# A change to a kernel

A Trainium2 kernel in raw Bass. Each change is traced through the code before it is run; then its result is given, and at the end why.

## The inputs

From the reference program:

~~~python
kernel_name = 'mk_prb_d1_jaxref_r2_1632b0'
~~~

The reference program's inputs, by name, type and shape:

~~~text
L0_attn_x: float32 [8, 1024, 512]
L0_attn_wq: float32 [512, 16, 32]
L0_attn_wk: float32 [512, 16, 32]
L0_attn_wv: float32 [512, 16, 32]
L0_attn_wo: float32 [512, 512]
L0_attn_omega: float32 [128, 32]
L0_attn_ln1_g: float32 [512]
L0_attn_ln1_b: float32 [512]
L0_attn_w1: float32 [512, 2048]
L0_attn_b1: float32 [2048]
L0_attn_w2: float32 [2048, 512]
L0_attn_b2: float32 [512]
L0_attn_ln2_g: float32 [512]
L0_attn_ln2_b: float32 [512]
L0_ffn_W_r: float32 [512, 512]
L0_ffn_W_k: float32 [512, 512]
L0_ffn_W_v: float32 [512, 512]
L0_ffn_mu_r: float32 [512]
L0_ffn_mu_k: float32 [512]
~~~

## The kernel

This version passes the check below. Parts that the changes do not touch are left out, as marked.

~~~python
import concourse.bass as bass
from concourse import mybir
from collections import namedtuple
from contextlib import ExitStack, nullcontext
FP32 = mybir.dt.float32
FP32R = mybir.dt.float32r
ALU = mybir.AluOpType
ACT = mybir.ActivationFunctionType
AX = mybir.AxisListType
P = 128
D = 512
H = 16
KD = D // H
M = 128
FF = 2048
NC = D // P
HC = P // KD
FC = FF // P
KW = KD + 2
TG = 2
GT = TG * P
W = D
KB = 1024
SBUF_START, SBUF_END = 16512, 229344
ATTEND = (("wk_hi", 8192), ("wk_lo", 8192), ("wr_hi", 8192), ("wr_lo", 8192), ("mix0_hi", 4096), ("mix0_lo", 4096),
# ... lines 26 to 33 left out
ATTEND_LATE = (("sq", 128), ("top", 128), ("below", 128), ("den", 128), ("rden", 128), ("mask", 32), ("n1_stats", 64),
               ("n1_mv", 32), ("n1_base", 32), ("n1_negmean", 32), ("n1_power", 32), ("n1_rstd", 32), ("n1_shift", 32),
               ("gain", 2048), ("offset", 2048), ("y_turned", 4096))
FFN_ALONE = (("hid0", 2048), ("hid1", 2048), ("bias2", 2048), ("gain2", 2048), ("offset2", 2048), ("bias1", 64),
             ("n2_stats", 64), ("n2_base", 32), ("n2_negmean", 32), ("n2_power", 32), ("n2_rstd", 32), ("n2_shift", 32))
FFN_LATE = (("t3_2_lo", 1024), ("t3_3_hi", 1024), ("t3_3_lo", 1024), ("t3_4_hi", 1024),
            ("t3_4_lo", 1024), ("t3_5_hi", 1024), ("t3_5_lo", 1024), ("t3_6_hi", 1024), ("t3_6_lo", 1024),
            ("t3_7_lo", 1024), ("hs", 2048))
FFN_OVER = (("wa0_hi", "wk_hi", 0), ("wa0_lo", "wk_hi", 4096), ("wb0_hi", "wk_hi", 8192), ("wb0_lo", "wk_hi", 12288),
# ... lines 43 to 58 left out
KEYS_OVER = (("wk_hi", "wk_hi", 0), ("wk_lo", "wk_lo", 0), ("wq_hi", "wr_hi", 0), ("wq_lo", "wr_lo", 0),
# ... lines 60 to 67 left out
SHARED = (("wk_hi", (P, NC, D), FP32R), ("wk_lo", (P, NC, D), FP32R), ("wr_hi", (P, NC, D), FP32R),
# ... lines 69 to 75 left out
KEYS_LATE = (("z_sum", 8192), ("z_all", 8192), ("kv_out", 2176), ("fold_rows", 128), ("z_turned", 2048), ("z_rows", 256), ("floor", 512), ("om4", 512),
             ("sq", 128), ("top", 128), ("below", 128), ("n0_stats", 64), ("n0_mv", 32), ("n0_base", 32),
             ("n0_negmean", 32), ("n0_power", 32), ("n0_rstd", 32), ("n0_shift", 32))
USCALE = float(KD) ** -0.25
FLOOR = 1e-6 * float(M) ** 0.5
EPS0, EPS1 = 1e-5, 1e-6
TERMS = ((0, 0), (0, 1), (1, 0))
class Scope:
    def __init__(self, nc, name, places=None, shared=()):
        self.nc, self.name, self.places, self.shared, self.sems = nc, name, places, shared, []
    def sbuf_tensor(self, name, shape, dt):
        if name in self.shared:
            return nullcontext(self.shared[name])
        if self.places is None:
            return self.nc.sbuf_tensor(self.name + name, shape, dt)
        return nullcontext(self.nc.alloc_sbuf_tensor_at(self.name + name, shape, dt, offset=self.places[name]))
    def psum_tensor(self, name, shape, dt):
        return self.nc.psum_tensor(self.name + name, shape, dt)
    def sem(self, name):
        self.sems.append(self.nc.alloc_semaphore(self.name + name))
        return self.sems[-1]
def end_of(nc, *scopes):
    nc.all_engine_barrier()
    nc.clear_and_free_semaphores([s for scope in scopes for s in scope.sems])
    nc.all_engine_barrier()
Early = namedtuple("Early", "scope q_loaded x_loaded mu_loaded carried diff_ready mix_full mix_hi mix_ready sums_stored")
Programs = namedtuple("Programs", "sync gpsimd scalar vector tensor scope")
def lay_out(at, *tensors):
    places = {}
    for name, size in tensors:
        places[name] = at
        at += size
    assert at <= SBUF_END
    return places, at
def tile_of(cols, t):
    return cols.rearrange("p (n t) -> p t n", t=TG)[:, t]
def load_turned(sp, dst, src, loaded):
    for b in range(HC):
        sp.dma_start(dst[b * KD:(b + 1) * KD, :, :].rearrange("p c (a n) -> p c a n", a=HC),
                     src.rearrange("(a i) (c b) n -> b i c a n", a=HC, b=HC)[b]).then_inc(loaded, 16)
class Bank:
    def __init__(self, mem, ctx, name):
        self.t = ctx.enter_context(mem.psum_tensor(name, [P, W], FP32))
        self.full = mem.sem(name + "_full")
        self.free = mem.sem(name + "_free")
BankAt = namedtuple("BankAt", "t")
class Pair:
    def __init__(self, mem, ctx, name, shape):
        self.hi = ctx.enter_context(mem.sbuf_tensor(name + "_hi", shape, FP32R))
        self.lo = ctx.enter_context(mem.sbuf_tensor(name + "_lo", shape, FP32R))
    def __getitem__(self, key):
        return (self.hi[key], self.lo[key])
def f32(ap):
    return ap.bitcast(FP32)
def wait(eng, sem, value):
    if isinstance(value, int) and value <= 0:
        return
    eng.wait_ge(sem, value)
def wait_alone(eng, sem, value, passed):
    wait(eng, sem, value)
    eng.sem_inc(passed, 1)
def product(pe, out, stationary, moving, start, stop):
    for n, (a, b) in enumerate(TERMS):
        last = pe.matmul(out, stationary[a], moving[b], start=start and n == 0,
                         stop=stop and n == len(TERMS) - 1)
    return last
def halves(bank):
    return bank.t[:, :].rearrange("p (a n) -> p a n", a=2)
def by_half(bank):
    return bank[:, :].rearrange("p (a n) -> p a n", a=2)
def by_head(bank):
    return bank[:, :].rearrange("p (h k) -> p h k", h=H)
def by_group(dram):
    return dram.rearrange("(g t p) d -> g p t d", t=TG, p=P)
def by_pairs(dram):
    return dram.rearrange("(g p t) d -> g p t d", t=TG, p=P)
def row_on_all(vector, n):
    return vector.rearrange("(a n) -> a n", a=1).broadcast_to([P, n])
def make_identity(pool, ident, made):
    pool.memset(ident[:, :], 0.0).then_inc(made, 1)
    pool.wait_ge(made, 1)
    pool.affine_select(out=ident[:, :], in_=ident[:, :], compare_op=ALU.not_equal, fill=1.0, base=0,
                       pattern=[[-1, P]], channel_multiplier=1).then_inc(made, 1)
def split_weights(mem, ctx, name, weights, stages, banks=(), ident=None):
    loaded = [mem.sem(f"{name}_loaded{s}") for s in range(len(stages))]
    turned_full = mem.sem(name + "_turned")
# ... lines 162 to 175 left out
    every = range(len(weights))
    def load(sp, part=every):
        for n in part:
            src = weights[n][0]
            if n >= ns:
                sp.wait_ge(done, through[n - ns])
            sp.dma_start(stages[n % ns], src).then_inc(loaded[n % ns], 16)
    def turn(pe, at):
        for k, (n, _, _, fill, m) in enumerate(steps):
            if k not in at:
                continue
            pe.wait_ge(loaded[n % ns], 16 * (n // ns + 1))
            if fill >= len(banks):
                pe.wait_ge(done, k - len(banks) + 1)
            for c in range(NC):
                last = pe.transpose(banks[fill % len(banks)].t[:, c * P:(c + 1) * P],
                                    stages[n % ns][:, m, c * P:(c + 1) * P], ident[:, :])
            last.then_inc(turned_full, 1)
    def hi(act, part=every, at=range(len(steps))):
        for k, (n, src, dst, fill, _) in enumerate(steps):
            if n not in part or k not in at:
                continue
            if fill is None:
                act.wait_ge(loaded[n % ns], 16 * (n // ns + 1))
            else:
                act.wait_ge(turned_full, fill + 1)
            act.activation(dst[0], src, ACT.Copy).then_inc(rounded, 1)
    def lo(dve, part=every, at=range(len(steps))):
        for k, (n, src, dst, _, _) in enumerate(steps):
            if n not in part or k not in at:
                continue
            dve.wait_ge(rounded, k + 1)
            dve.tensor_tensor(dst[1], src, f32(dst[0]), ALU.subtract).then_inc(done, 1)
    return load, turn, hi, lo, done, through
class Norm:
    def __init__(self, mem, ctx, name, eps):
        def sb(n, shape):
            return ctx.enter_context(mem.sbuf_tensor(f"{name}_{n}", shape, FP32))
# ... lines 214 to 225 left out
    def init(self, pool):
        pool.memset(self.power[:, :], -0.5).then_inc(self.root, 1)
    def reduce(self, dve, g, tiles):
        c, n = self.chain, 6
        for t in range(TG):
            dve.bn_stats(self.stats[:, t, :], tiles[t]).then_inc(c, 1)
        for t in range(TG):
            wait_alone(dve, c, g * n + 1 + t, self.passed)
            dve.bn_aggr(self.mv[:, t, :], self.stats[:, t, :]).then_inc(c, 1)
        dve.wait_ge(c, g * n + 4)
        dve.tensor_scalar(self.base[:, :], self.mv[:, :, 1], self.eps, None, ALU.add).then_inc(c, 1)
        dve.tensor_scalar(self.negmean[:, :], self.mv[:, :, 0], -1.0, None, ALU.mult).then_inc(c, 1)
    def invert(self, pool, g):
        pool.wait_ge(self.chain, g * 6 + 6)
        pool.wait_ge(self.root, g + 1)
        pool.tensor_tensor(self.rstd[:, :], self.base[:, :], self.power[:, :], ALU.pow).then_inc(self.root, 1)
        pool.wait_ge(self.root, g + 2)
        pool.tensor_tensor(self.shift[:, :], self.negmean[:, :], self.rstd[:, :], ALU.mult).then_inc(self.ready, 1)
PE_KEYS_END = (("keys", "k", 0, -1), ("keys", "k", 1, -1), ("keys", "kv", 0, -3), ("keys", "proj", 0, -2),
               ("keys", "q", 0, -1), ("keys", "q", 1, -1), ("keys", "proj", 1, -2), ("keys", "fold", 0, -3),
               ("keys", "v", 0, -1), ("keys", "v", 1, -1), ("next", "turn", 0, 0), ("keys", "kv", 0, -2),
               ("keys", "proj", 0, -1), ("next", "turn", 1, 0), ("next", "turn", 2, 0), ("next", "turn", 3, 0),
               ("next", "turn", 4, 0), ("next", "turn", 5, 0), ("keys", "fold", 0, -2), ("keys", "proj", 1, -1),
               ("next", "turn", 6, 0), ("next", "turn", 7, 0), ("next", "turn", 8, 0), ("next", "turn", 9, 0),
               ("next", "turn", 10, 0), ("next", "turn", 11, 0), ("keys", "kv", 0, -1), ("keys", "fold", 0, -1))
DVE_KEYS_END = (("keys", "v_sum", 1, -2), ("keys", "sq_q", 0, -2), ("keys", "sq_q", 1, -2), ("keys", "turn_k", 0, -1),
                ("keys", "turn_k", 1, -1), ("keys", "kv", 0, -3), ("keys", "top", 0, -2), ("keys", "sq", 0, -1),
                ("keys", "z", 0, -3), ("keys", "turn_q", 0, -1), ("keys", "top", 1, -2), ("keys", "sq", 1, -1),
                ("keys", "turn_q", 1, -1), ("keys", "sq_q", 0, -1), ("keys", "sq_q", 1, -1), ("next", "first", 0, 0),
                ("keys", "kv", 0, -2), ("keys", "top", 0, -1), ("next", "lo", 0, 0), ("next", "lo", 1, 0),
                ("next", "lo", 2, 0), ("keys", "z", 0, -2), ("next", "mixed", 0, 0), ("keys", "top", 1, -1),
# ... lines 257 to 260 left out
ACT_KEYS_END = (("keys", "k", 0, -1), ("keys", "k", 1, -1), ("keys", "exp", 0, -2), ("keys", "exp", 1, -2),
# ... lines 262 to 270 left out
POOL_KEYS_END = (("keys", "z", 0, -2), ("keys", "z", 1, -2), ("keys", "z", 2, -2), ("keys", "z", 3, -2),
# ... lines 272 to 274 left out
                 ("keys", "z", 6, -1), ("keys", "z", 7, -1))
SP_KEYS_END = (("next", "w", 0, 0), ("next", "w", 1, 0), ("next", "w", 2, 0), ("keys", "u", 0, -2),
               ("keys", "kt_out", 0, -1), ("keys", "kt_in", 0, -1), ("next", "w", 3, 0), ("next", "w", 4, 0),
               ("keys", "u", 0, -1), ("next", "x", 0, 0), ("next", "mu", 0, 0), ("next", "w", 5, 0),
               ("keys", "sums", 0, -2), ("next", "w", 6, 0), ("next", "q", 0, 0), ("next", "w", 7, 0),
               ("keys", "sums", 0, -1))
def keys_pass(nc, places, shared, early, wo, w_r, w_k, w_v, mu_r, mu_k, x, wq, wk, wv, omega, xn_d, xT_d, xt_d, kt_d, u_d, kv_d, n_batches, groups_per_batch):
    G = n_batches * groups_per_batch
    GB = groups_per_batch
    x_g, xn_g = by_pairs(x), by_pairs(xn_d)
    mem = Scope(nc, "keys_", places, {name: shared[name] for name in ("omegaT", "ident", "sq_all")})
    ctx = ExitStack()
    with ctx:
        def sb(name, shape, dt=FP32):
            return ctx.enter_context(mem.sbuf_tensor(name, shape, dt))
        def sem(name):
            return mem.sem(name)
        w = {n: Pair(mem, ctx, "w" + n, [P, NC, D]) for n in "qkv"}
        omT = sb("omegaT", [P, M])
        ident = sb("ident", [P, P])
# ... lines 295 to 321 left out
        kv_out = sb("kv_out", [P, H, KW])
        norm = Norm(mem, ctx, "n0", EPS0)
        w_next = {n: (shared[f"w{n}_hi"], shared[f"w{n}_lo"]) for n in ("k", "r", "v", "o")}
        qT_next, mix_next = shared["qT"], (shared["mix0_hi"], shared["mix0_lo"])
        xT_next, mu_next = shared["xTf"], shared["mu"]
        diff_next, mixed_next = shared["diff"], shared["mixed"]
        ring = [ctx.enter_context(mem.psum_tensor(f"ring{n}", [P, W], FP32)) for n in range(3)]
        sums = ctx.enter_context(mem.psum_tensor("sums", [P, W], FP32))
        feat = [Bank(mem, ctx, f"feat{j}") for j in range(HC)]
        k_bank, q_bank, v_bank = (ring[0], ring[1]), (ring[2], ring[0]), (ring[1], ring[2])
        sp_passed, pool_passed = sem("sp_passed"), sem("pool_passed")
        ident_made = sem("ident_made")
        omega_loaded, omega_turned = sem("omega_loaded"), sem("omega_turned")
        omega_ready = sem("omega_ready")
        x_loaded, xn_ready, xn_stored = sem("x_loaded"), sem("xn_ready"), sem("xn_stored")
        first_turned, x_split = sem("first_turned"), sem("x_split")
# ... lines 338 to 341 left out
        k_full, k_free = [sem(f"k_full{t}") for t in range(TG)], [sem(f"k_free{t}") for t in range(TG)]
# ... lines 343 to 352 left out
        sums_stored = early.sums_stored
# ... lines 354 to 374 left out
        load_next, turn_next, hi_next, lo_next, next_split, next_through = split_weights(
            mem, ctx, "w2", next_halves, next_stages, next_banks, ident)
        def matrix(n):
            return range(n * n_w // 3, (n + 1) * n_w // 3)
        def pieces(g):
            return range(NC) if g == G - 1 else range((g + 1) % GB, (g + 1) % GB + 1) if g >= GB - 1 else ()
        def pieces_before(g):
            return max(0, g - GB + 1)
        def fold_bank(g, c):
            return feat[c].t if g == G - 1 else sums
        def first_bank(n):
            return (sums, ring[2])[n]
        def rows(j):
            return slice(j * KD, (j + 1) * KD)
        PE_BODY = [("k", 0, 1), ("k", 1, 1), ("kv", 0, -1), ("proj", 0, 0), ("q", 0, 1), ("q", 1, 1), ("v", 0, 1),
                   ("proj", 1, 0), ("fold", 0, -1), ("v", 1, 1)]
        DVE_BODY = [("v_sum", 1, 0), ("sq_q", 0, 0), ("sq_q", 1, 0), ("turn_k", 0, 1), ("turn_k", 1, 1),
                    ("kv", 0, -1), ("top", 0, 0), ("sq", 0, 1), ("stats", 0, 3), ("z", 0, -1), ("split", 0, 2), ("split", 1, 2),
                    ("top", 1, 0), ("sq", 1, 1), ("v_sum", 0, 1), ("turn_q", 0, 1), ("turn_q", 1, 1), ("turn_x", 0, 3)]
        ACT_BODY = [("k", 0, 1), ("k", 1, 1), ("exp", 0, 0), ("exp", 1, 0), ("exp", 2, 0), ("exp", 3, 0),
                    ("split", 0, 2), ("split", 1, 2), ("q", 0, 1), ("q", 1, 1), ("norm", 0, 3), ("v_out", 0, 1),
                    ("fold", 0, -1), ("exp", 4, 0), ("exp", 5, 0), ("exp", 6, 0), ("exp", 7, 0), ("v_out", 1, 1)]
        POOL_BODY = [("z", 0, 0), ("z", 1, 0), ("stats", 0, 3), ("z", 2, 0), ("z", 3, 0), ("z", 4, 0), ("z", 5, 0),
                     ("z", 6, 0), ("z", 7, 0)]
        SP_BODY = [("u", 0, 0), ("xt_in", 0, 2), ("kt_out", 0, 1), ("kt_in", 0, 1), ("whole", 0, 2), ("sums", 0, -1),
                   ("x", 0, 4), ("xn", 0, 3), ("xt_out", 0, 3)]
        HEAD = [("x", 0, 0), ("stats", 0, 0), ("weights", 0, 0), ("norm", 0, 0), ("first", 0, 0), ("first", 1, 0),
# ... lines 402 to 408 left out
        def run(eng, do, order, head=HEAD):
            def body(g, b, i):
                for job, n, lead in order:
                    if isinstance(g, int) and not 0 <= g + lead < G:
                        continue
                    own_b, own_i = (i + lead) // GB, (i + lead) % GB
                    if job == "fold" and not pieces(g + lead) or job == "sums" and NC - 1 not in pieces(g + lead):
                        continue
                    do(job, n, g + lead, b + own_b if own_b else b, own_i)
            for job, n, g in head:
                do(job, n, g, 0, g)
            for g in range(G - 2):
                body(g, g // GB, g % GB)
        def last_groups(do, do_next, order):
            for where, job, n, g in order:
                if where == "next":
                    do_next(job, n)
                elif job == "fold" and not pieces(G + g) or job == "sums" and NC - 1 not in pieces(G + g):
                    continue
                else:
                    do(job, n, G + g, (G + g) // GB, (G + g) % GB)
        block = ctx.enter_context(nc.Block())
        @block.sync
        def _(sp):
            for j in range(HC):
                sp.dma_start(om4[:, j * KD:(j + 1) * KD], omega).then_inc(omega_loaded, 16)
            def do(job, n, g, b, i):
                if job == "x":
                    wait(sp, xn_ready, TG * g)
                    sp.dma_start(xin[:, :, :], x_g[g]).then_inc(x_loaded, 16)
                    if isinstance(g, int) and g == 0:
                        load_w(sp)
# ... lines 441 to 443 left out
                if job == "xt_out":
                    wait_alone(sp, x_turned, TG * g + TG, sp_passed)
                    sp.dma_start(xt_d[g], xn_turned[:, :, :, :].rearrange("p b j t -> p b (j t)")).then_inc(xt_stored, 16)
                if job == "xt_in":
                    sp.wait_ge(xt_stored, 16 * g + 16)
# ... lines 449 to 529 left out
            def do_next(job, n):
                if job == "diff":
                    pool.wait_ge(early.carried, 1)
                    pool.wait_ge(early.x_loaded, 16)
                    pool.wait_ge(u_turned, TG * G)
                    pool.tensor_tensor(diff_next[:, :, :], xT_next[:, :, 1:1 + GT], xT_next[:, :, 0:GT], ALU.subtract)\
                        .then_inc(early.diff_ready, 1)
                if job == "mix":
                    pool.wait_ge(early.mix_hi, 1)
                    pool.tensor_tensor(mix_next[1][:, :, :], mixed_next[:, :, :], f32(mix_next[0][:, :, :]), ALU.subtract)\
                        .then_inc(early.mix_ready, 1)
# ... lines 541 to 608 left out
            def do_next(job, n):
                if job == "hi":
                    for t in range(TG):
                        act.wait_ge((k_full, q_full, v_full, v_full)[n // 4][t], G)
                    hi_next(act, at=(n,))
                if job == "mix":
                    act.wait_ge(early.mix_full, 1)
                    act.activation(mix_next[0][:, :, :], mixed_next[:, :, :], ACT.Copy).then_inc(early.mix_hi, 1)
# ... lines 617 to 619 left out
        def _(dve):
# ... lines 621 to 699 left out
            def do_next(job, n):
                if job == "first":
                    for t in range(TG):
                        dve.wait_ge(sq_ready[t], G)
                    dve.memset(xT_next[:, :, 0:1], 0.0).then_inc(early.carried, 1)
                if job == "lo":
                    lo_next(dve, at=(n,))
                if job == "mixed":
                    dve.wait_ge(early.mu_loaded, 16 * 2)
                    dve.wait_ge(early.diff_ready, 1)
                    dve.wait_ge(k_turned, TG * G)
                    for c in range(NC):
                        last_mix = dve.scalar_tensor_tensor(out=mixed_next[:, c, :], in0=diff_next[:, c, :],
                                                            scalar=mu_next[:, 0, c:c + 1], in1=xT_next[:, c, 0:GT],
                                                            op0=ALU.mult, op1=ALU.add)
                    last_mix.then_inc(early.mix_full, 1)
            run(dve, do, DVE_BODY)
            last_groups(do, do_next, DVE_KEYS_END)
        @block.tensor
        def _(pe):
            pe.wait_ge(omega_loaded, 16 * HC)
            pe.wait_ge(ident_made, 2)
            pe.transpose(sums[:, 0:P], om4[:, :], ident[:, :]).then_inc(omega_turned, 1)
            pe.wait_ge(omega_ready, 1)
            def do(job, n, g, b, i):
# ... lines 725 to 731 left out
                if job in ("q", "k", "v"):
# ... lines 733 to 741 left out
                    if job == "q":
# ... lines 743 to 745 left out
                        else:
                            pe.wait_ge(k_free[0], g + 1)
                    if job == "v":
                        bank, full = v_bank[n], v_full[n]
                        pe.wait_ge((k_free[1], q_free[0])[n], g + 1)
                    for c in range(NC):
                        tile = [tile_of(part, n) for part in xT[g % 2][:, c, :]]
# ... lines 753 to 805 left out
                        last.then_inc(folded, 1)
            def do_next(job, n):
                if job == "turn":
                    if n < len(ring):
                        pe.wait_ge((q_free[1], v_free[0], v_free[1])[n], G)
                    turn_next(pe, (n,))
            run(pe, do, PE_BODY)
            last_groups(do, do_next, PE_KEYS_END)
    end_of(nc, mem)
AttendLeft = namedtuple("AttendLeft", "mix_full mix_ready carried k_full r_full out_full out_free wo_full wo_free num_full "
                        "num_free o_ready belowT_ready feat_full feat_free ka_ready "
                        "r_stored y_stored yT_stored part_stored")
def attend_pass(nc, places, shared, early, ln1_g, ln1_b, w2, xn_d, xT_d, u_d, kv_d, y_d, yT_d, r_d,
                den_d, rden_d, part_d, n_batches, groups_per_batch):
    G = n_batches * groups_per_batch
    GB = groups_per_batch
    S = GB * GT
    xn_g, y_g, r_g = by_pairs(xn_d), by_pairs(y_d), by_group(r_d)
    mem = Scope(nc, "attend_", places, shared)
    ctx = ExitStack()
    with ctx:
        def sb(name, shape, dt=FP32):
            return ctx.enter_context(mem.sbuf_tensor(name, shape, dt))
        def sem(name):
            return mem.sem(name)
        w = {n: Pair(mem, ctx, "w" + n, [P, NC, D]) for n in ("k", "r", "v", "o")}
        omT = sb("omegaT", [P, M])
        ident = sb("ident", [P, P])
# ... lines 834 to 863 left out
        part = sb("part", [P, 4, D // 2])
        part_out = [sb("part_out", [P, 3, 2, D // 2], FP32R), sb("part_last", [P, 1, 2, D // 2], FP32R)]
        turn = ctx.enter_context(mem.psum_tensor("turn", [P, W], FP32))
        feat = [Bank(mem, ctx, f"feat{j}") for j in range(HC)]
        num = Bank(mem, ctx, "num")
        num_bank = [num.t, turn]
        gated = [Bank(mem, ctx, f"gated{t}") for t in range(TG)]
        sp_passed = sem("sp_passed")
        mask_made, pick_ready = sem("mask_made"), sem("pick_ready")
        consts_loaded = sem("consts_loaded")
        q_loaded, x_loaded, xb_loaded = (early.q_loaded, sem("q_loaded1")), early.x_loaded, sem("xb_loaded")
        kv_loaded = sem("kv_loaded")
        kvz_cleared, kvz_ready = sem("kvz_cleared"), sem("kvz_ready")
        carried, diff_ready = early.carried, early.diff_ready
        mix_full, mix_hi, mix_ready = early.mix_full, early.mix_hi, early.mix_ready
        act_k2_ready, ka_hi, ka_ready = sem("act_k2_ready"), sem("ka_hi"), sem("ka_ready")
        k_full, k_free = [sem(f"k_full{n}") for n in range(2)], [sem(f"k_free{n}") for n in range(2)]
        r_full, r_free = [sem(f"r_full{n}") for n in range(2)], [sem(f"r_free{n}") for n in range(2)]
        out_full, out_free = [sem(f"out_full{n}") for n in range(2)], [sem(f"out_free{n}") for n in range(2)]
        wo_full, wo_free = [sem(f"wo_full{n}") for n in range(2)], [sem(f"wo_free{n}") for n in range(2)]
        r_stored = sem("r_stored")
        top_ready, below_chain = sem("top_ready"), sem("below_chain")
        below_turned, belowT_ready = sem("below_turned"), sem("belowT_ready")
# ... lines 887 to 894 left out
        PE_BODY = [("num", 0, -1), ("num", 1, -1), ("num", 2, -1), ("num", 3, -1), ("max", 0, 0), ("k", 0, 0),
                   ("max", 1, 0), ("k", 1, 0), ("r", 0, 0), ("below", 0, 0), ("feat", 0, 0), ("r", 1, 0), ("out", 0, 0),
                   ("feat", 1, 0), ("out", 1, 0), ("wo", 0, -1), ("wo", 1, -1)]
        DVE_BODY = [("top", 0, 0), ("top", 1, 0), ("recip", 0, -1), ("below", 0, 0), ("mix", 0, 1), ("exp", 0, 0),
                    ("o", 0, -1), ("out", 0, 0), ("turn_y", 0, -2), ("hi", 1, 0), ("out", 1, 0), ("mix", 1, 1), ("wo", 0, -1),
                    ("wo", 1, -1), ("stats", 0, -1), ("part_lo", 0, 0)]
        ACT_BODY = [("num", 0, -1), ("num", 1, -1), ("num", 2, -1), ("num", 3, -1), ("norm", 0, -2), ("k", 0, 0),
                    ("k", 1, 0), ("below", 0, 0), ("kv", 0, 0), ("r", 0, 0), ("exp", 0, 0), ("mix", 0, 1), ("r", 1, 0),
                    ("oT", 0, -1), ("exp", 1, 0), ("mix", 1, 1), ("part_hi", 0, 0)]
        POOL_BODY = [("diff", 0, 1), ("k", 0, 0), ("k", 1, 0), ("norm", 0, -2), ("mix", 0, 1), ("oT", 0, -1),
                     ("stats", 0, -1), ("mix", 1, 1),
                   ("part_sums", 0, 0)]
        SP_BODY = [("load_x", 0, 1), ("q", 0, 1), ("den_store", 0, -1), ("den_load", 0, -1), ("rden_store", 0, -1),
# ... lines 908 to 910 left out
        HEAD = [("mix", 1)]
        OF_BATCH = {"kv": 0, "part_load": 0, "part_sums": 0, "part_hi": 1, "part_lo": 2, "part_store": 3}
        def run(eng, do, order):
            def body(g, b, i):
                for job, n, lead in order:
                    if isinstance(g, int) and not 0 <= g + lead < G:
                        continue
                    if job in OF_BATCH and i != OF_BATCH[job]:
                        continue
                    do(job, n, g + lead, b, (i + lead) % GB)
            for job, n in HEAD:
                do(job, n, 0, 0, 0)
            for g in range(G - 1):
                body(g, g // GB, g % GB)
        def load_kv(sp, b):
            sp.wait_ge(early.sums_stored, 16 * b + 16)
            sp.dma_start(kv_in[:, :, :, :].rearrange("p c j k -> p (c j k)"), kv_d[b]).then_inc(kv_loaded, 16)
        def sync(sp):
            load_kv(sp, 0)
# ... lines 930 to 932 left out
            def do(job, n, g, b, i):
# ... lines 934 to 937 left out
                if job == "load_x":
                    wait_alone(sp, carried, g + 1, sp_passed)
                    sp.dma_start(xT[:, :, 1:1 + GT], xT_d[g]).then_inc(x_loaded, 16)
                if job == "kv":
                    wait_alone(sp, kvz_ready, 2 * b + 2, sp_passed)
                    if not (isinstance(b, int) and b == n_batches - 1):
                        load_kv(sp, b + 1)
                if job == "part_load":
                    wait_alone(sp, part_ready, 2 * b, sp_passed)
                    sp.dma_start(part[:, :, :].rearrange("p (a d) k -> p a (d k)", a=2),
                                 w2.rearrange("(n a p) k -> n p a k", a=2, p=P)[b]).then_inc(part_loaded, 16)
                if job == "part_store":
                    wait_alone(sp, part_ready, 2 * b + 2, sp_passed)
                    for at, src in zip((slice(0, 3), slice(3, 4)), part_out):
                        sp.dma_start(part_d[b][:, at, :, :], f32(src[:, :, :, :])).then_inc(part_stored, 16)
                if job == "den_store":
                    wait_alone(sp, num.free, NC * g + NC, sp_passed)
                    sp.dma_start(den_d[g], raw[0:P:KD, :, GT:2 * GT]).then_inc(den_stored, 16)
                if job == "den_load":
                    wait_alone(sp, den_stored, 16 * g + 16, sp_passed)
# ... lines 958 to 983 left out
                if job == "store_yT":
                    wait_alone(sp, y_turns, TG * g + TG, sp_passed)
                    sp.dma_start(yT_d[g], y_turned[:, :, :, :].rearrange("p b j t -> p b (j t)")).then_inc(yT_stored, 16)
            run(sp, do, SP_BODY)
            return do
        def gpsimd(pool):
# ... lines 990 to 996 left out
            def do(job, n, g, b, i):
                if job == "diff":
                    pool.wait_ge(x_loaded, 16 * g + 16)
                    pool.wait_ge(carried, g + 1)
                    wait(pool, mix_full, 2 * g)
                    pool.tensor_tensor(diff[:, :, :], xT[:, :, 1:1 + GT], xT[:, :, 0:GT], ALU.subtract)\
                        .then_inc(diff_ready, 1)
# ... lines 1004 to 1034 left out
            def exps(cc, j, g):
                act.wait_ge(feat[j].full, 4 * g + 3 + cc)
                act.activation(feat[j].t[:, :], feat[j].t[:, :], ACT.Exp).then_inc(e_ready[j], 1)
# ... lines 1038 to 1096 left out
        def vector(dve):
            def do(job, n, g, b, i):
                if job == "mix":
# ... lines 1100 to 1106 left out
                    if n == 1 and i == GB - 1:
                        dve.wait_ge(mix_full, 2 * g + 2)
                        dve.memset(xT[:, :, 0:1], 0.0).then_inc(carried, 1)
                    elif n == 1:
                        dve.wait_ge(mix_full, 2 * g + 2)
                        dve.tensor_copy(xT[:, :, 0:1], xT[:, :, GT:GT + 1]).then_inc(carried, 1)
                if job == "top":
                    for j in range(HC):
# ... lines 1115 to 1171 left out
        def tensor(pe):
            def rows(j):
                return slice(j * KD, (j + 1) * KD)
            def do(job, n, g, b, i):
                if job == "max":
                    pe.wait_ge(q_loaded[g % 2], 64 * (g // 2) + 64)
                    for c in range(NC):
                        for j in range(HC):
# ... lines 1180 to 1224 left out
                    pe.wait_ge(oT_ready, g + 1)
                    pe.wait_ge(out_free[n], min(g + 2, G) if isinstance(g, int) else g + 2)
                    for c in range(NC):
                        last = product(pe, gated[n].t[:, :], [tile_of(part, n) for part in oT[:, c, :]], w["o"][:, c, :],
                                       start=c == 0, stop=c == NC - 1)
                    last.then_inc(wo_full[n], 1)
                if job == "k":
                    pe.wait_ge(mix_ready, 2 * g + 1)
                    wait(pe, out_free[n], g)
                    wait(pe, wo_free[n], g - 1)
                    for a in range(2):
                        at = 2 * n + a
                        for c in range(NC):
                            last = product(pe, gated[n].t[:, a * GT:(a + 1) * GT], w["k"][:, c, at * P:(at + 1) * P],
                                           mix[0][:, c, :], start=c == 0, stop=c == NC - 1)
                    last.then_inc(k_full[n], 1)
                if job == "r":
                    pe.wait_ge(mix_ready, 2 * g + 2)
                    pe.wait_ge(k_free[n], g + 1)
                    for c in range(NC):
                        last = product(pe, gated[n].t[:, :], mix[1][:, c, n * P:(n + 1) * P], w["r"][:, c, :],
# ... lines 1246 to 1256 left out
        left = AttendLeft(mix_full, mix_ready, carried, k_full[1], r_full[1], out_full[1], out_free, wo_full[1], wo_free,
                          num.full, num.free, o_ready, belowT_ready,
                          [f.full for f in feat], [f.free for f in feat], ka_ready, r_stored, y_stored, yT_stored, part_stored)
        return Programs(sync, gpsimd, scalar, vector, tensor, mem), left, ident
def feed_forward_pass(nc, places, left, ident, x, w1, b1, w2, b2, ln2_g, ln2_b, y_d, yT_d, r_d, part_d, out, n_groups):
    G = n_groups
    x_g, y_g, r_g, out_g = by_group(x), by_group(y_d), by_group(r_d), by_group(out)
    NH = FC // 2
    HB = 4
    NQ = 3
    Q = D // 2
    mem = Scope(nc, "ffn_", places)
    ctx = ExitStack()
    with ctx:
        def sb(name, shape, dt=FP32):
            return ctx.enter_context(mem.sbuf_tensor(name, shape, dt))
        def sem(name):
            return mem.sem(name)
# ... lines 1275 to 1318 left out
        def stage(k):
            return stages[k % len(stages)].rearrange("p (c n) -> p c n", c=pieces[k][2])
# ... lines 1321 to 1323 left out
        PE_BODY = [("w1", 1, 0), ("w1", 2, 0), ("w2", 0, 0), ("w1", 3, 0), ("w2", 1, 0), ("w1", 4, 0), ("w2", 2, 0),
                   ("w1", 5, 0), ("w2", 3, 0), ("w1", 6, 0), ("w2", 4, 0), ("w1", 7, 0), ("w2", 5, 0),
                   ("w2", 6, 0), ("w1", 0, 1), ("w2", 7, 0)]
        ACT_BODY = [("w1", 1, 0), ("hs", 1, 0), ("w1", 2, 0), ("end", 0, -1), ("hs", 2, 0), ("w1", 3, 0), ("hs", 3, 0),
                    ("w1", 4, 0), ("hs", 4, 0), ("w1", 5, 0), ("hs", 5, 0), ("w1", 6, 0), ("hs", 6, 0), ("turn", 0, 1),
                    ("w1", 7, 0), ("hs", 7, 0), ("w1", 0, 1), ("hs", 0, 1)]
        DVE_BODY = [("w1", 1, 0), ("hs", 1, 0), ("stats", 0, -1), ("w1", 2, 0), ("hs", 2, 0), ("w1", 3, 0), ("hs", 3, 0),
# ... lines 1331 to 1333 left out
        POOL_BODY = [("end", 0, 0)]
        SP_BODY = [("t", 2, 0), ("t", 3, 0), ("t", 4, 0), ("end", 0, -1), ("base", 0, 0), ("t", 5, 0), ("t", 6, 0),
                   ("t", 7, 0), ("y", 0, 1), ("t", 0, 1), ("t", 1, 1)]
        def run(eng, do, order, head=()):
            for job, n, g in head:
                do(job, n, g)
            for g in range(1, G):
                for job, n, lead in order:
                    if g + lead < G:
                        do(job, n, g + lead)
        def step(g, n):
            return NH * (g - 1) + n
        def bank_use(g, n):
            return n // HB if g == 0 else NH // HB + NH // 2 * (g - 1) + n // 2
        def room(n):
            return ((left.k_full, G), (left.r_full, G), (left.r_full, G), (left.out_full, G), (left.num_full, NC * G),
                    (left.num_full, NC * G), (left.wo_full, G), (left.wo_full, G))[n]
# ... lines 1351 to 1413 left out
            def rest():
                run(sp, do, SP_BODY)
                do("end", 0, G - 1)
# ... lines 1417 to 1439 left out
            def rest():
                run(pool, do, POOL_BODY)
# ... lines 1442 to 1514 left out
            def rest():
                run(act, do, ACT_BODY, (("w1", 0, 1), ("hs", 0, 1)))
                do("end", 0, G - 1)
# ... lines 1518 to 1616 left out
            def rest():
                run(dve, do, DVE_BODY, (("w1", 0, 1), ("hs", 0, 1)))
                do("stats", 0, G - 1)
            return do, rest
        def tensor(pe):
            def do(job, n, g):
                if job == "w1":
# ... lines 1624 to 1626 left out
                    if g == 0:
                        pe.wait_ge(w_split, 2 * n + 1)
                        if n < HB:
                            pe.wait_ge(left.feat_free[n], 4 * G)
                    wait(pe, bank.free, bank_use(g, n))
                    for a in range(2):
                        for c in range(NC):
                            last = product(pe, bank.t[:, a * GT:(a + 1) * GT], wa[n][:, c, a * P:(a + 1) * P],
                                           yT[:, c, :], start=c == 0, stop=c == NC - 1)
                    last.then_inc(bank.full, 1)
                if job == "w2" and g == 0:
                    pe.wait_ge(h_ready[n % HB], n // HB + 1)
                    pe.wait_ge(w_split, 2 * n + 2)
                    for t in range(TG):
                        if n == 0:
                            pe.wait_ge(left.belowT_ready, G)
                            pe.wait_ge(left.num_free, NC * G)
                        for a in range(2):
                            last = product(pe, result[t].t[:, :], hT[n % HB][:, a, t * P:(t + 1) * P],
# ... lines 1646 to 1675 left out
            def rest():
                run(pe, do, PE_BODY, (("w1", 0, 1),))
            return do, rest
        return Programs(sync, gpsimd, scalar, vector, tensor, mem), y_loaded, stored
PE_CROSSING = (("attend", "num", 0, -2), ("attend", "num", 1, -2), ("attend", "num", 2, -2), ("attend", "num", 3, -2),
# ... lines 1681 to 1690 left out
DVE_CROSSING = (("attend", "top", 0, -1), ("attend", "top", 1, -1), ("attend", "recip", 0, -2),
# ... lines 1692 to 1700 left out
ACT_CROSSING = (("attend", "num", 0, -2), ("attend", "num", 1, -2), ("attend", "num", 2, -2), ("attend", "num", 3, -2),
# ... lines 1702 to 1710 left out
POOL_CROSSING = (("attend", "norm", 0, -3), ("attend", "k", 0, -1), ("attend", "k", 1, -1), ("attend", "oT", 0, -2),
                 ("attend", "stats", 0, -2), ("attend", "norm", 0, -2), ("attend", "oT", 0, -1),
                 ("ffn", "base", 0, 0), ("attend", "stats", 0, -1), ("attend", "norm", 0, -1), ("ffn", "end", 0, 0))
SP_CROSSING = (("attend", "part_store", 0, -1), ("attend", "den_store", 0, -2), ("attend", "xb", 0, -2), ("attend", "den_load", 0, -2),
# ... lines 1715 to 1724 left out
def performer_and_gated_block(nc, x, wq, wk, wv, wo, omega, ln1_g, ln1_b, w1, b1, w2, b2, ln2_g, ln2_b,
                              w_r, w_k, w_v, mu_r, mu_k, out):
    B, S, _ = x.shape
    n_groups = B * S // GT
    rows = [B * S, D]
    x_rows = x.rearrange("b s d -> (b s) d")
    out_rows = out.rearrange("b s d -> (b s) d")
    xn_d = nc.dram_tensor("xn_d", rows, FP32, kind="Internal").ap()
    xT_d = nc.dram_tensor("xT_d", [n_groups, P, NC, GT], FP32, kind="Internal").ap()
    xt_d = nc.dram_tensor("xt_d", [n_groups, P, H, KD * TG], FP32, kind="Internal").ap()
    kt_d = nc.dram_tensor("kt_d", [n_groups, P, H, KD * TG], FP32, kind="Internal").ap()
    u_d = nc.dram_tensor("u_d", [n_groups, P, H, KD * TG], FP32, kind="Internal").ap()
    y_d = nc.dram_tensor("y_d", rows, FP32, kind="Internal").ap()
    yT_d = nc.dram_tensor("yT_d", [n_groups, P, H, KD * TG], FP32, kind="Internal").ap()
    r_d = nc.dram_tensor("r_d", rows, FP32, kind="Internal").ap()
    kv_d = nc.dram_tensor("kv_d", [B, P, H * KW], FP32, kind="Internal").ap()
    places, alone = lay_out(SBUF_START, *ATTEND)
    keys_places, _ = lay_out(alone, *KEYS_LATE)
# ... lines 1743 to 1746 left out
    for name, over, at in KEYS_OVER:
        keys_places[name] = places[over] + at
    scope = Scope(nc, "early_")
    early = Early(scope, *[scope.sem(name) for name in Early._fields[1:]])
    shared = {name: nc.alloc_sbuf_tensor_at("shared_" + name, list(shape), dt, offset=places[name])
              for name, shape, dt in SHARED}
    keys_pass(nc, keys_places, shared, early, wo, w_r, w_k, w_v, mu_r, mu_k, x_rows, wq, wk, wv, omega, xn_d, xT_d, xt_d, kt_d, u_d,
              kv_d, B, S // GT)
    den_d = nc.dram_tensor("den_d", [n_groups, HC, NC, GT], FP32, kind="Internal").ap()
    rden_d = nc.dram_tensor("rden_d", [n_groups, HC, NC, GT], FP32, kind="Internal").ap()
    part_d = nc.dram_tensor("part_d", [FC // 2, P, 4, 2, D // 2], FP32, kind="Internal").ap()
    attend, left, ident = attend_pass(nc, places, shared, early, ln1_g, ln1_b, w2, xn_d, xT_d, u_d, kv_d, y_d, yT_d, r_d, den_d,
                                      rden_d, part_d, B, S // GT)
    for name, over, at in FFN_OVER:
        ffn_places[name] = places[over] + at
    ffn, y_loaded, stored = feed_forward_pass(
        nc, ffn_places, left, ident, x_rows, w1, b1, w2, b2, ln2_g, ln2_b, y_d, yT_d, r_d, part_d, out_rows, n_groups)
    def crossing(eng, attend_do, ffn_do, order):
        for where, job, n, g in order:
            if where == "attend":
                attend_do(job, n, n_groups + g, B - 1, S // GT + g)
            else:
                ffn_do(job, n, g)
    with nc.Block() as block:
        @block.sync
        def _(sp):
            attend_do, (ffn_do, ffn_rest) = attend.sync(sp), ffn.sync(sp)
            crossing(sp, attend_do, ffn_do, SP_CROSSING)
            ffn_rest()
            sp.wait_ge(y_loaded, 16 * n_groups)
            sp.wait_ge(stored, 16 * n_groups + 16)
        @block.gpsimd
        def _(pool):
            attend_do, (ffn_do, ffn_rest) = attend.gpsimd(pool), ffn.gpsimd(pool)
            crossing(pool, attend_do, ffn_do, POOL_CROSSING)
            ffn_rest()
        @block.scalar
        def _(act):
            attend_do, (ffn_do, ffn_rest) = attend.scalar(act), ffn.scalar(act)
            crossing(act, attend_do, ffn_do, ACT_CROSSING)
            ffn_rest()
        @block.vector
        def _(dve):
            attend_do, (ffn_do, ffn_rest) = attend.vector(dve), ffn.vector(dve)
            crossing(dve, attend_do, ffn_do, DVE_CROSSING)
            ffn_rest()
        @block.tensor
        def _(pe):
            attend_do, (ffn_do, ffn_rest) = attend.tensor(pe), ffn.tensor(pe)
            crossing(pe, attend_do, ffn_do, PE_CROSSING)
            ffn_rest()
    end_of(nc, attend.scope, ffn.scope, early.scope)
_INS = ['L0_attn_x', 'L0_attn_wq', 'L0_attn_wk', 'L0_attn_wv', 'L0_attn_wo', 'L0_attn_omega', 'L0_attn_ln1_g',
        'L0_attn_ln1_b', 'L0_attn_w1', 'L0_attn_b1', 'L0_attn_w2', 'L0_attn_b2', 'L0_attn_ln2_g', 'L0_attn_ln2_b',
        'L0_ffn_W_r', 'L0_ffn_W_k', 'L0_ffn_W_v', 'L0_ffn_mu_r', 'L0_ffn_mu_k']
_OUTS = [((8, 1024, 512), 'float32')]
def kernel(**inputs):
# ... lines 1804 to 1809 left out
    for name in _INS:
        a = _np.ascontiguousarray(inputs[name])
        arrays[f"in_{name}_dram"] = a
        args.append(nc.dram_tensor(f"in_{name}_dram", a.shape, _mybir.dt.from_np(a.dtype), kind="ExternalInput").ap())
    for i, (shape, dtype) in enumerate(_OUTS):
        dt = _mybir.dt.from_np(_np.dtype(dtype))
        args.append(nc.dram_tensor(f"out_{i}_dram", shape, dt, kind="ExternalOutput").ap())
# ... lines 1817 to 1821 left out
~~~

## The check

Each version is built for the chip and then run in the instruction-level simulator with its race detector on. The run must end, and the outputs must be finite and agree with the reference within bounds. A version can fail by a data race, a semaphore race, a deadlock, NaN or inf, wrong values, a read of memory that it has not written, or a refusal by the build. The simulator fills memory that was never written with NaN and refuses most reads of bytes that still belong to an earlier tile.

## Change 1, to the kernel above

~~~diff
--- before.py
+++ after.py
@@ -98,7 +98,7 @@
     nc.all_engine_barrier()
     nc.clear_and_free_semaphores([s for scope in scopes for s in scope.sems])
     nc.all_engine_barrier()
-Early = namedtuple("Early", "scope q_loaded x_loaded mu_loaded carried diff_ready mix_full mix_hi mix_ready sums_stored")
+Early = namedtuple("Early", "scope q_loaded x_loaded mu_loaded carried diff_ready mix_full mix_hi mix_ready sums_stored k_full0 k_full1")
 Programs = namedtuple("Programs", "sync gpsimd scalar vector tensor scope")
 def lay_out(at, *tensors):
     places = {}
@@ -247,7 +247,7 @@
                ("keys", "proj", 0, -1), ("next", "turn", 1, 0), ("next", "turn", 2, 0), ("next", "turn", 3, 0),
                ("next", "turn", 4, 0), ("next", "turn", 5, 0), ("keys", "fold", 0, -2), ("keys", "proj", 1, -1),
                ("next", "turn", 6, 0), ("next", "turn", 7, 0), ("next", "turn", 8, 0), ("next", "turn", 9, 0),
-               ("next", "turn", 10, 0), ("next", "turn", 11, 0), ("keys", "kv", 0, -1), ("keys", "fold", 0, -1))
+               ("next", "turn", 10, 0), ("next", "turn", 11, 0), ("keys", "kv", 0, -1), ("next", "k", 0, 0), ("next", "k", 1, 0), ("keys", "fold", 0, -1))
 DVE_KEYS_END = (("keys", "v_sum", 1, -2), ("keys", "sq_q", 0, -2), ("keys", "sq_q", 1, -2), ("keys", "turn_k", 0, -1),
                 ("keys", "turn_k", 1, -1), ("keys", "kv", 0, -3), ("keys", "top", 0, -2), ("keys", "sq", 0, -1),
                 ("keys", "z", 0, -3), ("keys", "turn_q", 0, -1), ("keys", "top", 1, -2), ("keys", "sq", 1, -1),
@@ -278,7 +278,7 @@
                ("keys", "u", 0, -1), ("next", "x", 0, 0), ("next", "mu", 0, 0), ("next", "w", 5, 0),
                ("keys", "sums", 0, -2), ("next", "w", 6, 0), ("next", "q", 0, 0), ("next", "w", 7, 0),
                ("keys", "sums", 0, -1))
-def keys_pass(nc, places, shared, early, wo, w_r, w_k, w_v, mu_r, mu_k, x, wq, wk, wv, omega, xn_d, xT_d, xt_d, kt_d, u_d, kv_d, n_batches, groups_per_batch):
+def keys_pass(nc, places, shared, shared_banks, early, wo, w_r, w_k, w_v, mu_r, mu_k, x, wq, wk, wv, omega, xn_d, xT_d, xt_d, kt_d, u_d, kv_d, n_batches, groups_per_batch):
     G = n_batches * groups_per_batch
     GB = groups_per_batch
     x_g, xn_g = by_pairs(x), by_pairs(xn_d)
@@ -325,7 +325,7 @@
         qT_next, mix_next = shared["qT"], (shared["mix0_hi"], shared["mix0_lo"])
         xT_next, mu_next = shared["xTf"], shared["mu"]
         diff_next, mixed_next = shared["diff"], shared["mixed"]
-        ring = [ctx.enter_context(mem.psum_tensor(f"ring{n}", [P, W], FP32)) for n in range(3)]
+        ring = [*shared_banks, ctx.enter_context(mem.psum_tensor("ring2", [P, W], FP32))]
         sums = ctx.enter_context(mem.psum_tensor("sums", [P, W], FP32))
         feat = [Bank(mem, ctx, f"feat{j}") for j in range(HC)]
         k_bank, q_bank, v_bank = (ring[0], ring[1]), (ring[2], ring[0]), (ring[1], ring[2])
@@ -809,13 +809,23 @@
                     if n < len(ring):
                         pe.wait_ge((q_free[1], v_free[0], v_free[1])[n], G)
                     turn_next(pe, (n,))
+                if job == "k":
+                    pe.wait_ge(early.mix_ready, 1)
+                    pe.wait_ge(next_split, 10 + n)
+                    for a in range(2):
+                        at = 2 * n + a
+                        for c in range(NC):
+                            last = product(pe, ring[n][:, a * GT:(a + 1) * GT],
+                                           [part[:, c, at * P:(at + 1) * P] for part in w_next["k"]],
+                                           [part[:, c, :] for part in mix_next], start=c == 0, stop=c == NC - 1)
+                    last.then_inc((early.k_full0, early.k_full1)[n], 1)
             run(pe, do, PE_BODY)
             last_groups(do, do_next, PE_KEYS_END)
     end_of(nc, mem)
 AttendLeft = namedtuple("AttendLeft", "mix_full mix_ready carried k_full r_full out_full out_free wo_full wo_free num_full "
                         "num_free o_ready belowT_ready feat_full feat_free ka_ready "
                         "r_stored y_stored yT_stored part_stored")
-def attend_pass(nc, places, shared, early, ln1_g, ln1_b, w2, xn_d, xT_d, u_d, kv_d, y_d, yT_d, r_d,
+def attend_pass(nc, places, shared, shared_banks, early, ln1_g, ln1_b, w2, xn_d, xT_d, u_d, kv_d, y_d, yT_d, r_d,
                 den_d, rden_d, part_d, n_batches, groups_per_batch):
     G = n_batches * groups_per_batch
     GB = groups_per_batch
@@ -867,7 +877,7 @@
         feat = [Bank(mem, ctx, f"feat{j}") for j in range(HC)]
         num = Bank(mem, ctx, "num")
         num_bank = [num.t, turn]
-        gated = [Bank(mem, ctx, f"gated{t}") for t in range(TG)]
+        gated = [BankAt(bank) for bank in shared_banks]
         sp_passed = sem("sp_passed")
         mask_made, pick_ready = sem("mask_made"), sem("pick_ready")
         consts_loaded = sem("consts_loaded")
@@ -877,7 +887,7 @@
         carried, diff_ready = early.carried, early.diff_ready
         mix_full, mix_hi, mix_ready = early.mix_full, early.mix_hi, early.mix_ready
         act_k2_ready, ka_hi, ka_ready = sem("act_k2_ready"), sem("ka_hi"), sem("ka_ready")
-        k_full, k_free = [sem(f"k_full{n}") for n in range(2)], [sem(f"k_free{n}") for n in range(2)]
+        k_full, k_free = [early.k_full0, early.k_full1], [sem(f"k_free{n}") for n in range(2)]
         r_full, r_free = [sem(f"r_full{n}") for n in range(2)], [sem(f"r_free{n}") for n in range(2)]
         out_full, out_free = [sem(f"out_full{n}") for n in range(2)], [sem(f"out_free{n}") for n in range(2)]
         wo_full, wo_free = [sem(f"wo_full{n}") for n in range(2)], [sem(f"wo_free{n}") for n in range(2)]
@@ -1228,7 +1238,7 @@
                         last = product(pe, gated[n].t[:, :], [tile_of(part, n) for part in oT[:, c, :]], w["o"][:, c, :],
                                        start=c == 0, stop=c == NC - 1)
                     last.then_inc(wo_full[n], 1)
-                if job == "k":
+                if job == "k" and g > 0:
                     pe.wait_ge(mix_ready, 2 * g + 1)
                     wait(pe, out_free[n], g)
                     wait(pe, wo_free[n], g - 1)
@@ -1750,12 +1760,13 @@
     early = Early(scope, *[scope.sem(name) for name in Early._fields[1:]])
     shared = {name: nc.alloc_sbuf_tensor_at("shared_" + name, list(shape), dt, offset=places[name])
               for name, shape, dt in SHARED}
-    keys_pass(nc, keys_places, shared, early, wo, w_r, w_k, w_v, mu_r, mu_k, x_rows, wq, wk, wv, omega, xn_d, xT_d, xt_d, kt_d, u_d,
+    shared_banks = [nc.alloc_psum_tensor(f"shared_bank{n}", [P, W], FP32) for n in range(TG)]
+    keys_pass(nc, keys_places, shared, shared_banks, early, wo, w_r, w_k, w_v, mu_r, mu_k, x_rows, wq, wk, wv, omega, xn_d, xT_d, xt_d, kt_d, u_d,
               kv_d, B, S // GT)
     den_d = nc.dram_tensor("den_d", [n_groups, HC, NC, GT], FP32, kind="Internal").ap()
     rden_d = nc.dram_tensor("rden_d", [n_groups, HC, NC, GT], FP32, kind="Internal").ap()
     part_d = nc.dram_tensor("part_d", [FC // 2, P, 4, 2, D // 2], FP32, kind="Internal").ap()
-    attend, left, ident = attend_pass(nc, places, shared, early, ln1_g, ln1_b, w2, xn_d, xT_d, u_d, kv_d, y_d, yT_d, r_d, den_d,
+    attend, left, ident = attend_pass(nc, places, shared, shared_banks, early, ln1_g, ln1_b, w2, xn_d, xT_d, u_d, kv_d, y_d, yT_d, r_d, den_d,
                                       rden_d, part_d, B, S // GT)
     for name, over, at in FFN_OVER:
         ffn_places[name] = places[over] + at
~~~

### Trace

1. The hunks, in order.
- `Early` gains `k_full0`, `k_full1`, allocated in the `early_` scope.
- `PE_KEYS_END` gains `("next","k",0,0)` and `("next","k",1,0)` between the last `kv` and the last `fold`.
- `keys_pass` takes `shared_banks`; `ring[0]` and `ring[1]` become those banks, `ring2` stays local.
- The PE `do_next` gains job `k`: waits on `early.mix_ready` and `next_split`, matmuls into `ring[n]`, increments `early.k_full0/1`.
- `attend_pass` takes `shared_banks`; `gated` becomes `BankAt` over them.
- Attend's `k_full` becomes the early pair.
- Attend's PE job `k` is skipped for `g == 0`.
- Two PSUM tensors `[128, 512]` fp32 are allocated before `keys_pass`.

2. PSUM space. Keys pass: 2 shared + `ring2` + `sums` + 4 `feat` = 8 banks, as before. Attend: `turn` + 4 `feat` + `num` + 2 shared = 8 banks. The Trainium skill, PSUM — Partial Sum Buffer, gives 8 banks of 2 KiB per partition, so both totals fit exactly. Does the permanent pair starve the feed-forward pass? Its bank setup (lines 1275 to 1318) is left out. The printed signature receives `left` and `ident` but no banks, and its waits on `left.feat_free` and `left.num_free` show that it reuses addresses freed when attend's `ctx` closed. The pair is now never freed, so six banks remain.

3. How many banks does the feed-forward pass use? Printed: `result[t]` for `t` in `range(TG)`, 2 banks. `bank_use` gives `n // HB` for `g == 0` with `HB = 4`, and the wait `pe.wait_ge(left.feat_free[n], 4 * G)` for `n < HB` gives four `w1` banks over the four `feat` banks. `result[t]` waits on `belowT_ready` and `num_free`, which match `turn` and `num`. That is 2 + 4 = 6. No printed PE wait points at the `gated` banks. `out_free` and `wo_free` sit in `left`, and their use is not printed. Six banks cover what is printed.

4. Do the addresses still match those waits? In both versions attend allocates `turn`, `feat0..3`, `num` in that order. Before, `gated` followed them. Now the pair precedes them and the six shift together. A feed-forward allocation in matching order shifts by the same two banks, so `result[0]` on `turn`, the `w1` banks on `feat`, and `result[1]` on `num` keep their pairing. This rests on allocation lines that are not printed.

5. Semaphore counts. `k_full[n]` in attend reached `g + 1` after group `g`. Group 0's increment now comes from the keys pass, and groups 1 to 31 add 31, giving G = 32 for `left.k_full`. `end_of(nc, mem)` clears only the keys scope, so the early value 1 survives. The final `end_of` clears `early.scope`. Inside `keys_pass` the name `k_full` remains the local pair, and `act.wait_ge((k_full, ...)[n // 4][t], G)` is untouched. `gated[n].full` and `.free` vanish; the printed uses are all `gated[n].t`.

6. Deadlock on `early.mix_ready >= 1`? The chain is pool `diff` (`carried`, `x_loaded`, `u_turned >= 64`), DVE `mixed`, ACT `mix`, pool `mix`. In the printed DVE order `mixed` comes after `("keys","z",0,-2)` and before `("keys","top",1,-1)`, so the DVE jobs ahead of it need PE work no later than `fold -2`, which precedes the new job. Only `fold -1` follows it on PE. The positions of `mix` on ACT and pool are left out. An ACT `fold -1` placed before `mix` would close a cycle, which the printed lines neither show nor exclude.

7. Are the weights ready? `w_next["k"]` is `wk_hi`/`wk_lo`, written by `hi_next` and `lo_next`. `done` (`next_split`) rises once per step `k` in `lo`, after `rounded >= k + 1`. `next_split >= 10` means steps 0 to 9 are complete. ACT's table `(k_full, q_full, v_full, v_full)[n // 4]` takes the steps in fours, with steps 0 to 3 overwriting the `wk` region. Those are covered for both `n`. The moving operand `mix0_hi/lo` is covered by `mix_ready`, which follows `mix_hi`.

8. Which banks do the turns use? `turn_next` runs for steps 0 to 11 and writes `banks[fill % len(banks)]`. `next_banks` is left out, but the wait `if n < len(ring): pe.wait_ge((q_free[1], v_free[0], v_free[1])[n], G)` identifies it. `q_bank[1]` is `ring[0]`, `v_bank[0]` is `ring[1]`, and `v_bank[1]` is `ring[2]`, so step `n` uses `ring[n % 3]`. Step 9 is then on `ring[0]`, step 10 on `ring[1]`, step 11 on `ring[2]`.

9. Is `ring[n]` free when the new matmuls write it? Job `n = 0` waits for `next_split >= 10`: `lo` of step 9 is done, and it followed `hi` of step 9 through `rounded`. Both readers of `ring[0]` are finished. Job `n = 1` waits for 11, which covers step 10 on `ring[1]`. The existing guard in `turn`, `done >= k - len(banks) + 1`, supports this. It treats step index and fill index as equal: turn 9 waits for 7, which is step 6 on the same bank. `PE_KEYS_END` also calls turns 0 to 11 by step index. With 12 turns, steps 0 to 11, the unturned steps come after them. The constants 10 and 11 agree.

10. Can `next_split` reach 11 without `fold -1`? DVE `lo` 0 to 2 are printed early, and turn 11 already needs `done >= 9` before `kv -1`. The positions of `lo` 9 and 10 and of `hi` 9 and 10 are left out. On DVE, `z -1` needs `fold -1` only if it consumes the fold; the printed ACT body owns `fold`. This stays open.

11. Later writers of `ring[0]` and `ring[1]` in the keys pass. The only PE job after the new ones is `fold -1`, and `fold_bank` returns `feat[c].t` for `g == G - 1`. `first_bank` touches `sums` and `ring[2]` in the head only. The `kv -1` job comes earlier on the same engine and its bank is not printed. If it used `ring[0]` or `ring[1]`, it would already overwrite turn 9 or 10 without a guard, so `sums` or `feat` is indicated.

12. Accumulation flags. For `a = 0`, columns 0:256 take 12 matmuls with `start` on the first. For `a = 1`, columns 256:512 start again. The Trainium skill, PSUM — Partial Sum Buffer, states that the first-matmul flag clears the bank's bits but not its data, and that matmuls complete in program order. Group `a = 0` is complete before the second clear, so its sums stand. Shapes are stationary `[128,128]` fp32r, moving `[128,256]`, output 256 fp32 within one bank.

13. Attend at `g = 0`. ACT waits on `k_full[n]`, reads `gated[n]`, which is the same tensor, after the barrier. The skipped block drops `mix_ready >= 1` and two waits that were void (`0` and `-1`). Job `r` still waits on `mix_ready >= 2` and `k_free[n] >= 1` before it overwrites the bank. `mix[0]` is rewritten for `g = 1` only after the barrier that follows the new reads. At `g = 31` the crossing passes an int, so `g > 0` holds.

14. Weighing. No fault follows from the printed lines. The possible ones are a feed-forward pass that needs more than six banks or relied on `gated` addresses (steps 3 and 4), and a cycle through `fold -1` (steps 6 and 10). The riskiest new access is the write into `ring[n]` over the turned weights, closed by `pe.wait_ge(next_split, 10 + n)`. The version is expected to pass.

Verdict before the run: it passes the check (chance of passing: 66 in 100).

### Result

The version passed the check. It also gave the right result on a Trainium2 chip.

## Why change 1 passed

A near version read memory that it had not written, or went out of bounds:

~~~text
RuntimeError: Attempt to read data for psum tensor attend_gated0 (id: 15) accessed memory that's potentially conflicting with
  - keys_ring0 (line 331, 
~~~

From that version to this one (the hunks that bear on the fault; 2 others are left out):

~~~diff
--- before.py
+++ after.py
@@ -326,8 +326,7 @@
         xT_next, mu_next = shared["xTf"], shared["mu"]
         diff_next, mixed_next = shared["diff"], shared["mixed"]
+        ring = [*shared_banks, ctx.enter_context(mem.psum_tensor("ring2", [P, W], FP32))]
         sums = ctx.enter_context(mem.psum_tensor("sums", [P, W], FP32))
         feat = [Bank(mem, ctx, f"feat{j}") for j in range(HC)]
-        ring_last = ctx.enter_context(mem.psum_tensor("ring2", [P, W], FP32))
-        ring = [ctx.enter_context(mem.psum_tensor(f"ring{n}", [P, W], FP32)) for n in range(2)] + [ring_last]
         k_bank, q_bank, v_bank = (ring[0], ring[1]), (ring[2], ring[0]), (ring[1], ring[2])
         sp_passed, pool_passed = sem("sp_passed"), sem("pool_passed")
@@ -879,5 +878,5 @@
         num = Bank(mem, ctx, "num")
         num_bank = [num.t, turn]
-        gated = [Bank(mem, ctx, f"gated{t}") for t in range(TG)]
+        gated = [BankAt(bank) for bank in shared_banks]
         sp_passed = sem("sp_passed")
         mask_made, pick_ready = sem("mask_made"), sem("pick_ready")
@@ -1762,10 +1761,11 @@
     shared = {name: nc.alloc_sbuf_tensor_at("shared_" + name, list(shape), dt, offset=places[name])
               for name, shape, dt in SHARED}
-    keys_pass(nc, keys_places, shared, early, wo, w_r, w_k, w_v, mu_r, mu_k, x_rows, wq, wk, wv, omega, xn_d, xT_d, xt_d, kt_d, u_d,
+    shared_banks = [nc.alloc_psum_tensor(f"shared_bank{n}", [P, W], FP32) for n in range(TG)]
+    keys_pass(nc, keys_places, shared, shared_banks, early, wo, w_r, w_k, w_v, mu_r, mu_k, x_rows, wq, wk, wv, omega, xn_d, xT_d, xt_d, kt_d, u_d,
               kv_d, B, S // GT)
     den_d = nc.dram_tensor("den_d", [n_groups, HC, NC, GT], FP32, kind="Internal").ap()
     rden_d = nc.dram_tensor("rden_d", [n_groups, HC, NC, GT], FP32, kind="Internal").ap()
     part_d = nc.dram_tensor("part_d", [FC // 2, P, 4, 2, D // 2], FP32, kind="Internal").ap()
-    attend, left, ident = attend_pass(nc, places, shared, early, ln1_g, ln1_b, w2, xn_d, xT_d, u_d, kv_d, y_d, yT_d, r_d, den_d,
+    attend, left, ident = attend_pass(nc, places, shared, shared_banks, early, ln1_g, ln1_b, w2, xn_d, xT_d, u_d, kv_d, y_d, yT_d, r_d, den_d,
                                       rden_d, part_d, B, S // GT)
     for name, over, at in FFN_OVER:
~~~

The change lets the keys pass compute group 0's `k` product and leave it in PSUM for the attend pass, where `if job == "k" and g > 0` skips the matmuls. The result has to cross `end_of(nc, mem)`, so the writer and the reader must use one tensor.

`shared_banks = [nc.alloc_psum_tensor(f"shared_bank{n}", ...)]` gives that tensor. `ring = [*shared_banks, ...]` writes it and `gated = [BankAt(bank) for bank in shared_banks]` reads it.

The near version kept `ring0`, `ring1` and `gated0`, `gated1` as separate tensors. It allocated them last in each pass, likely so that their addresses would coincide. The message names the pair: a read of `attend_gated0` conflicting with `keys_ring0`. The rule comes from the check and the message: most reads under one tensor's name are refused while the bytes belong to an earlier one. In the kernel above, `gated` had its own tensors too, but job `k` wrote them at `g == 0` before any read. What the near version would do on a chip is not run.

The write over the turned weights is held by `pe.wait_ge(next_split, 10 + n)`. It waits for `lo` of step 9 and of step 10, likely the last readers of `ring[0]` and `ring[1]`.

The trace in hindsight. Step 13 decided it, with "reads `gated[n]`, which is the same tensor, after the barrier". It closed that risk in one line, and the near version failed exactly there. The last step ranked the overwrite of `ring[n]` above it.

Steps 3 and 4 (feed-forward banks), 8 and 9 (`next_banks`, `steps`) and 11 (the `kv` bank) inferred left-out lines from printed waits.

The result settles the open doubts. The six remaining banks (8 minus 2) suffice for the feed-forward pass. No cycle closes through `fold -1`, as steps 6 and 10 left open. The waits for 10 and 11 drew no race report.

To carry over. When a result is computed in one pass and read in the next, check that the writer and the reader hold the same tensor handle, allocated outside both scopes, and not two tensors that share an address. Check also, if the next pass waits on the semaphore that announces the result, that it is not cleared at the boundary between the passes.
